# A change to a kernel

A Trainium2 kernel in Tile. Each change is traced through the code before it is run; then its result is given, and at the end why.

## The inputs

The reference program's inputs, by name, type and shape:

~~~text
L0_attn_u: float32 [2, 1024, 128]
L0_attn_W_in: float32 [772, 128]
L0_attn_conv_w: float32 [512, 4]
L0_attn_conv_b: float32 [512]
L0_attn_dt_bias: float32 [4]
L0_attn_A_log: float32 [4]
L0_attn_D: float32 [4]
L0_attn_norm_weight: float32 [256]
L0_attn_W_out: float32 [128, 256]
L0_ffn_w1: float32 [8, 128, 64]
L0_ffn_b1: float32 [8, 64]
L0_ffn_w2: float32 [8, 64, 128]
L0_ffn_b2: float32 [8, 128]
L0_ffn_centroids: float32 [8, 128]
L0_ffn_w_route: float32 [8, 128]
L1_attn_Wq: float32 [128, 128]
L1_attn_Wk: float32 [128, 128]
L1_attn_Wv: float32 [128, 128]
L1_attn_Wb: float32 [128]
L1_attn_ln_g: float32 [128]
L1_attn_ln_b: float32 [128]
L1_ffn_router_w: float32 [8, 128]
L1_ffn_experts_bias: float32 [8]
L1_ffn_w1: float32 [8, 128, 256]
L1_ffn_w3: float32 [8, 128, 256]
L1_ffn_w2: float32 [8, 256, 128]
L1_ffn_sw1: float32 [1, 128, 256]
L1_ffn_sw3: float32 [1, 128, 256]
L1_ffn_sw2: float32 [1, 256, 128]
L2_attn_ln_g: float32 [128]
L2_attn_ln_b: float32 [128]
L2_attn_w_qkv: float32 [128, 384]
L2_attn_b_qkv: float32 [384]
L2_attn_w_gate: float32 [128, 128]
L2_attn_b_gate: float32 [128]
L2_attn_w_proj: float32 [128, 128]
L2_attn_b_proj: float32 [128]
L2_ffn_norm1_w: float32 [128]
L2_ffn_Wq: float32 [128, 128]
L2_ffn_Wk: float32 [128, 32]
L2_ffn_Wv: float32 [128, 32]
L2_ffn_Wo: float32 [128, 128]
L2_ffn_norm2_w: float32 [128]
L2_ffn_router_w: float32 [128, 8]
L2_ffn_router_b: float32 [8]
L2_ffn_W1: float32 [8, 128, 512]
L2_ffn_b1: float32 [8, 512]
L2_ffn_W2: float32 [8, 128, 512]
L2_ffn_b2: float32 [8, 512]
L2_ffn_W3: float32 [8, 512, 128]
L2_ffn_b3: float32 [8, 128]
L3_attn_norm_w: float32 [128]
L3_attn_op_w: float32 [128, 128]
L3_attn_op_b: float32 [128]
L3_attn_f_in_w: float32 [514, 64]
L3_attn_f_conv_w: float32 [384, 4]
L3_attn_f_conv_b: float32 [384]
L3_attn_f_dt_bias: float32 [2]
L3_attn_f_A_log: float32 [2]
L3_attn_f_D: float32 [2]
L3_attn_f_gnorm_w: float32 [128]
L3_attn_f_outp_w: float32 [64, 128]
L3_attn_b_in_w: float32 [514, 64]
L3_attn_b_conv_w: float32 [384, 4]
L3_attn_b_conv_b: float32 [384]
L3_attn_b_dt_bias: float32 [2]
L3_attn_b_A_log: float32 [2]
L3_attn_b_D: float32 [2]
L3_attn_b_gnorm_w: float32 [128]
L3_attn_b_outp_w: float32 [64, 128]
L3_ffn_router_w: float32 [16, 128]
L3_ffn_router_bias: float32 [16]
L3_ffn_up_proj: float32 [16, 128, 64]
L3_ffn_gate_proj: float32 [16, 128, 64]
L3_ffn_down_proj: float32 [16, 64, 128]
L3_ffn_sh_gate: float32 [128, 128]
L3_ffn_sh_up: float32 [128, 128]
L3_ffn_sh_down: float32 [128, 128]
~~~

## The kernel

This version passes the check below. Parts that the changes do not touch are left out, as marked.

~~~python
from contextlib import ExitStack
import numpy as np
import concourse.bacc as bacc
import concourse.bass as bass
import concourse.tile as tile
from concourse import mybir
from concourse.bass_utils import run_bass_kernel_spmd
F32 = mybir.dt.float32
F32R = mybir.dt.float32r
I32 = mybir.dt.int32
AF = mybir.ActivationFunctionType
ALU = mybir.AluOpType
AX = mybir.AxisListType
PSUM = bass.MemoryType.PSUM
DRAM = bass.MemoryType.DRAM
P = 128
NB, SEQ = 2, 1024
T = NB * SEQ
NT = T // P
TPB = SEQ // P
G = 4
NG = NT // G
LATE = [b * NG // NB + n for n in range(NG // NB) for b in range(NB)]
# ... lines 24 to 29 left out
        self.parts, self.at, self.n = [], {}, 0
# ... lines 31 to 35 left out
        self.at[name] = (rows, self.n, dims)
# ... lines 37 to 42 left out
        self.t, self.at = t, pack.at
# ... lines 44 to 77 left out
def pack_l0(i):
# ... lines 79 to 91 left out
    k.add("wr", np.asarray(i["L0_ffn_w_route"]).T)
# ... lines 93 to 105 left out
def pack_l1(i):
# ... lines 107 to 112 left out
        same = row // (2 * b) == col // (2 * b)
# ... lines 114 to 120 left out
    k.add("wr", np.asarray(i["L1_ffn_router_w"]).T)
    k.add("br", rows_to_all(i["L1_ffn_experts_bias"]))
# ... lines 123 to 126 left out
def pack_l2(i):
# ... lines 128 to 136 left out
    half = P // 2
    theta = f(1.0) / f(10000.0) ** (np.arange(half, dtype=f) / f(half))
    ang = np.arange(SEQ, dtype=f)[:, None] * theta[None, :].astype(f)
    ang = ang.astype(f).reshape(TPB, P, half).transpose(1, 0, 2)
# ... lines 141 to 159 left out
    k.add("wr", i["L2_ffn_router_w"])
    k.add("br", rows_to_all(i["L2_ffn_router_b"]))
# ... lines 162 to 173 left out
def pack_l3(i):
# ... lines 175 to 190 left out
    k.add("wr", np.asarray(i["L3_ffn_router_w"]).T)
    k.add("br", rows_to_all(i["L3_ffn_router_bias"]))
# ... lines 193 to 213 left out
class Kern:
    def __init__(self, tc, c):
        self.tc, self.nc, self.c = tc, tc.nc, c
        self.turn = 0
        self.table, self.users = None, []
    def phase(self, name):
        table = self.nc.scalar.preload_act_table_set(name)
        for op in self.users or [self.table] * (self.table is not None):
            self.behind(table, op)
        self.table, self.users = table, []
    def act(self, out, in_, func, **kw):
        op = self.nc.scalar.activation(out, in_, func, **kw)
        if self.table is not None:
# ... lines 227 to 239 left out
    def copy(self, out, in_):
        self.turn += 1
        if self.turn % 2:
# ... lines 243 to 277 left out
    def normalise(self, pool, ps, x, xn, xT, xs=None, ms=None):
        for g in range(NG):
            mv, rs = self.moments(pool, lambda j: x[:, g * G + j, :], G, 1e-5, "ln")
            if ms is not None:
# ... lines 282 to 285 left out
            if xs is not None:
# ... lines 287 to 307 left out
    def top2(self, pool, lg, E):
# ... lines 309 to 311 left out
        cur, found = lg, []
# ... lines 313 to 327 left out
    def behind(self, op, first):
        self.tc.add_manual_dep(op.ins, first.ins.name, mybir.DependencyInfo(mybir.DependencyClass.NoSync, mybir.DependencyReason.SCHED_ONLY), reason="order")
# ... lines 330 to 341 left out
    def group_logits(self, ps, tag, lg, xT, g, w, bias, E):
        pl = ps.tile([P, G, E], F32, name="plg", tag=tag)
        for j in range(G):
            i = g * G + j
            self.mm(pl[:, j, :], xT[:, i * P : (i + 1) * P], w)
        self.nc.vector.tensor_add(grp(lg, g), pl, bias.unsqueeze(1).to_broadcast([P, G, E]))
    def logits(self, pool, ps, xT, w, bias, E):
# ... lines 349 to 351 left out
        lg = pool.tile([P, NT, E], F32, name="lg", tag="lg")
        self.nc.vector.tensor_add(lg, pl, bias.unsqueeze(1).to_broadcast([P, NT, E]))
        return lg
    def add_scaled(self, acc, i, out, w):
        self.nc.vector.scalar_tensor_tensor(acc[:, i, :], out, w, acc[:, i, :], ALU.mult, ALU.add)
class StateSpace:
    def __init__(self, K, pool, ps, parts):
        self.K, self.pool, self.ps, self.parts = K, pool, ps, parts
        for k, m in enumerate(parts):
            m["state"], m["halo"], m["front"], m["decay"], m["key"] = {}, {}, {}, {}, k
    def steps(self, dt):
        K, pool, ps, parts = self.K, self.pool, self.ps, self.parts
# ... lines 364 to 377 left out
        for k, m in enumerate(parts):
            na = m.get("rate")
            if na is None:
# ... lines 381 to 388 left out
    def stacked(self, units):
        K, ps = self.K, self.ps
# ... lines 391 to 393 left out
        for m, b, n in units:
# ... lines 395 to 397 left out
            l0 = (self.start(m, b, n) - b * TPB) * P
# ... lines 399 to 418 left out
    def front(self, units, busy=False):
        nc, K, ps = self.K.nc, self.K, self.ps
# ... lines 421 to 448 left out
        for (m, b, n), (_, xr, _, _, _) in zip(units, made):
            if n < TPB // G - 1:
# ... lines 451 to 461 left out
    def start(m, b, n):
        return b * TPB + (TPB // G - 1 - n if m["back"] else n) * G
    def decay(self, m, b, n, home, bufs, busy=False):
        K, ps = self.K, self.ps
# ... lines 466 to 472 left out
        bank = lambda name, shape=[P, W]: ps.tile(shape, F32, name=name, tag="ps")
# ... lines 474 to 493 left out
    def unit(self, m, b, n, busy=False):
        K, ps = self.K, self.ps
# ... lines 496 to 504 left out
        bank = lambda name, shape=[P, W]: ps.tile(shape, F32, name=name, tag="ps")
# ... lines 506 to 532 left out
        order = range(G - 1, -1, -1) if back else range(G)
        for a, j in enumerate(order):
            states.append((j, state))
            if n == TPB // G - 1 and a == G - 1:
# ... lines 537 to 540 left out
            for k in range(nx):
                if state is None:
                    nc.vector.tensor_copy(new[:, k, :], pst[:, k, :])
                    continue
                for h in range(2):
                    half = slice(64 * h, 64 * h + 64)
                    nc.vector.scalar_tensor_tensor(new[:, k, half], state[:, k, half], m["dec"][:, i0 + j, 2 * k + h : 2 * k + h + 1], pst[:, k, half], ALU.mult, ALU.add)
# ... lines 548 to 552 left out
        for k in range(nx):
            py = bank("py")
            for j in range(G):
                for h in range(2):
                    half = slice(64 * h, 64 * h + 64)
                    K.mm(py[half, j * P : (j + 1) * P], xdt[:, k, j, half], E[:, j, 2 * k + h, :])
            nc.vector.scalar_tensor_tensor(y[:, k, :], xs[:, k, :], m["D"][:, k : k + 1], py, ALU.mult, ALU.add)
            live = [(j, st) for j, st in states if st is not None]
# ... lines 561 to 582 left out
def together(*parts):
    live = list(parts)
    while live:
        live = [p for p in live if next(p, p) is not p]
def grp(a, g):
    return a[:, g * G : (g + 1) * G, :]
def layer0(K, x, xn, xT, w, e):
    nc, tc, c = K.nc, K.tc, K.c
    with ExitStack() as es:
        pa = es.enter_context(tc.tile_pool(name="a0", bufs=1))
        pf = es.enter_context(tc.tile_pool(name="f0", bufs=1))
        sa = es.enter_context(tc.tile_pool(name="sa0", bufs=5, space=PSUM))
        sf = es.enter_context(tc.tile_pool(name="sf0", bufs=3, space=PSUM))
        K.phase("sqrt_and_others")
        ms = pf.tile([P, NT], F32, name="ms")
        K.normalise(pf, sf, x, xn, xT, None, ms)
# ... lines 599 to 604 left out
        pcn = sf.tile([P, 8], F32, name="pcn", tag="ps")
        K.mm(pcn, cn, c["ident"][:8, :8])
        wr = pf.tile([P, 20], F32, name="wr")
        nc.vector.tensor_copy(wr[:, :8], pcn)
        nc.vector.tensor_copy(wr[:, 8:16], w["wr"])
        nc.vector.tensor_copy(wr[:, 16:], w["wdt"])
        pl = sf.tile([P, NT, 20], F32, name="pl", tag="ps")
        for i in range(NT):
            K.mm(pl[:, i, :], xT[:, i * P : (i + 1) * P], wr)
# ... lines 614 to 625 left out
        for n in range(TPB // G):
            space.front([(m, b, n) for b in range(NB)])
        K.phase("exp_and_others")
        space.steps(pl[:, :, 16:])
        together(*(space.decay(m, b, 0, pa, 2) for b in range(NB)))
# ... lines 631 to 634 left out
        lg = pf.tile(big, F32, name="lg")
        nc.vector.tensor_mul(lg, pl[:, :, :8], rn.unsqueeze(2).to_broadcast(big))
        nc.vector.tensor_add(lg, lg, pl[:, :, 8:16])
        m1, m2, _ = K.top2(pf, lg, 8)
        keep = pf.tile(big, F32, name="keep")
        gates = pf.tile(big, F32, name="gates")
        nc.vector.tensor_tensor(keep, lg, m2.unsqueeze(2).to_broadcast(big), ALU.is_ge)
        nc.vector.tensor_sub(gates, lg, m1.unsqueeze(2).to_broadcast(big))
# ... lines 643 to 659 left out
        def experts(g):
            pt = sf.tile([32, G, P], F32, name="pgt", tag="ps")
# ... lines 662 to 666 left out
            hT = []
            for k in range(4):
                ph = sf.tile([P, 512], F32, name="ph", tag="ps")
                K.mm(ph, e["w1"][:, k * P : (k + 1) * P], xT[:, g * 512 : (g + 1) * 512])
                hT.append(pf.tile([P, 512], F32, name="hT", bufs=6))
                K.act(hT[k], ph, AF.Gelu, bias=e["b1"][:, k : k + 1])
                pg = sf.tile([P, 512], F32, name="pg", tag="ps")
                K.mm(pg, spread[:, k * P : (k + 1) * P], gT.rearrange("p a b -> p (a b)"))
                nc.vector.tensor_mul(hT[k], hT[k], pg)
            po = sf.tile([P, G, P], F32, name="po", tag="ps")
            for j in range(G):
                for k in range(4):
                    K.mm(po[:, j, :], hT[k][:, j * P : (j + 1) * P], e["w2"][:, k, :], k == 0, False)
# ... lines 680 to 682 left out
        for n in range(TPB // G):
            if n:
                K.phase("exp_and_others")
                together(*(space.decay(m, b, n, pa, 2) for b in range(NB)))
                K.phase("gelu_and_others")
            together(*(space.unit(m, b, n) for b in range(NB)))
            for g in LATE[n * NB : n * NB + NB]:
# ... lines 690 to 695 left out
        K.table, K.users = None, []
def layer1(K, x, xn, xT, w, inp):
    nc, tc, c = K.nc, K.tc, K.c
    four = [P, G, P]
    with ExitStack() as es:
        pa = es.enter_context(tc.tile_pool(name="a1", bufs=1))
        pg = es.enter_context(tc.tile_pool(name="g1", bufs=1))
        pf = es.enter_context(tc.tile_pool(name="f1", bufs=1))
        sa = es.enter_context(tc.tile_pool(name="sa1", bufs=4, space=PSUM))
        sf = es.enter_context(tc.tile_pool(name="sf1", bufs=4, space=PSUM))
        K.normalise(pf, sf, x, xn, xT, inp["lists"][0])
        with tc.tile_pool(name="r1", bufs=1) as pr:
            m1, m2, hot = K.top2(pr, K.logits(pr, sf, xT, w["wr"], w["br"], 8), 8)
            d = Dispatch(K, pf, pr, sf, hot, 8, P, inp["lists"])
# ... lines 710 to 716 left out
        def block(n0):
# ... lines 718 to 729 left out
            pt = sf.tile([P, 2, P], F32, name="pxb", tag="ps")[:, :m, :]
# ... lines 731 to 734 left out
            pgt = sf.tile([P, 2, 2, P], F32, name="pgb", tag="ps")[:, :m]
            put = sf.tile([P, 2, 2, P], F32, name="pub", tag="ps")[:, :m]
# ... lines 737 to 744 left out
            po = sf.tile([P, 2, P], F32, name="pob", tag="ps")[:, :m, :]
# ... lines 746 to 758 left out
        def shared(g):
            rhs = xT[:, g * 512 : (g + 1) * 512]
            hT = pe.tile([P, 2, 512], F32, name="hT")
            for k in range(2):
                pgt = sf.tile([P, 512], F32, name="pgt", tag="ps")
                put = sf.tile([P, 512], F32, name="put", tag="ps")
# ... lines 765 to 768 left out
                nc.vector.tensor_mul(hT[:, k, :], sg, put)
            po = sf.tile(four, F32, name="po", tag="ps")
            for j in range(G):
                for k in range(2):
                    K.mm(po[:, j, :], hT[:, k, j * P : (j + 1) * P], t2[:, k, :], k == 0, k == 1)
# ... lines 774 to 866 left out
        S = [None] * NB
        def scan(t):
            for b in range(NB):
                i = b * TPB + t
# ... lines 871 to 881 left out
                if t < TPB - 1:
# ... lines 883 to 890 left out
        def close(g):
            mv, rs = K.moments(pg, lambda j: o[:, g * G + j, :], G, 1e-5, "lo", True)
            for j in range(G):
                i = g * G + j
                nc.vector.tensor_scalar(o[:, i, :], o[:, i, :], mv[:, j, 0:1], rs[:, j : j + 1], ALU.subtract, ALU.mult)
            nc.gpsimd.tensor_mul(grp(o, g), grp(o, g), w["g"].unsqueeze(1).to_broadcast(four))
            nc.gpsimd.tensor_add(grp(o, g), grp(o, g), w["b"].unsqueeze(1).to_broadcast(four))
        together(*(delta(g, b) for b, g in enumerate(LATE[:NB])))
        for n0 in range(0, d.n, 2):
            block(n0)
        for t in range(G):
            scan(t)
        together(*(delta(g, b) for b, g in enumerate(LATE[NB:])))
        for g in LATE[:NB]:
            close(g)
        for t in range(G, TPB):
            scan(t)
        for g in LATE[NB:]:
            close(g)
        for g in range(NG):
            shared(g)
        K.table, K.users = None, []
        for g in LATE:
            d.fetch(pe, acc, g, w12)
            K.act(grp(acc, g), grp(acc, g), AF.Silu)
            nc.vector.tensor_mul(grp(acc, g), grp(acc, g), grp(o, g))
            nc.vector.tensor_add(grp(x, g), grp(x, g), grp(acc, g))
def layer2(K, x, xn, xT, w, inp):
    nc, tc, c = K.nc, K.tc, K.c
    four = [P, G, P]
    flat = lambda a: a.rearrange("p a b -> p (a b)")
    with ExitStack() as es:
        keep = es.enter_context(tc.tile_pool(name="k2", bufs=1))
        s = keep.tile([P, NT, P], F32, name="s")
        h = keep.tile([P, NT, P], F32, name="h")
        hT = keep.tile([P, T], F32, name="hnT")
        rs = keep.tile([P, NT], F32, name="rs")
        lg = keep.tile([P, NT, 8], F32, name="lg")
        r2 = keep.tile([P, NT], F32, name="r2")
        normed = {}
        def norm(gs):
            for i in range(gs[0] * G, gs[-1] * G + G):
                K.sumsq(keep, rs[:, i : i + 1], h[:, i, :])
            at = slice(gs[0] * G, gs[-1] * G + G)
            K.powers(rs[:, at], rs[:, at], 1.0 / P, 1e-6)
            for g in gs:
                normed[g] = keep.tile(four, F32, name="hn", bufs=2)
                for j in range(G):
                    i = g * G + j
                    nc.vector.scalar_tensor_tensor(normed[g][:, j, :], h[:, i, :], rs[:, i : i + 1], w["n2"], ALU.mult, ALU.mult)
                nc.sync.dma_start(inp["lists"][0].rearrange("(i p) d -> p i d", p=P)[:, g * G : (g + 1) * G, :], normed[g])
        def hidden_columns(g, ps, tag):
            pt = ps.tile(four, F32, name="tp", tag=tag)
            for j in range(G):
                nc.tensor.transpose(pt[:, j, :], normed[g][:, j, :], c["ident"])
            K.copy(hT[:, g * G * P : (g + 1) * G * P], flat(pt))
        with ExitStack() as e1:
            pf = e1.enter_context(tc.tile_pool(name="f2", bufs=1))
            K.phase("sqrt_and_others")
            seqs = [Attention(K, pf, xn, w, h, b) for b in range(NB)]
            ms = keep.tile([P, NT], F32, name="ms")
            with tc.tile_pool(name="sn2", bufs=8, space=PSUM) as sn, tc.tile_pool(name="p2", bufs=1) as pp:
                n1 = w["n1"].rearrange("p (f two) -> p f two", two=2)
                turn = {}
                for n, a in (("cos", 0), ("sin", 0), ("cos", 1), ("sin", 1)):
                    turn[n, a] = pp.tile([P, TPB, 64], F32, name=f"{n}{a}")
                    nc.gpsimd.tensor_mul(turn[n, a], w[n], n1[:, :, a].unsqueeze(1).to_broadcast([P, TPB, 64]))
                K.normalise(pp, sn, x, xn, xT, None, ms)
                K.rsqrt(r2, ms, 1.0, 1e-5)
                for a in seqs:
                    a.prepare(pp, sn, ms, turn)
            for rate, log in inp["rates"]:
                nc.scalar.activation(rate, log, AF.Exp)
            pl = e1.enter_context(tc.tile_pool(name="l2", bufs=1))
            for a in seqs:
                a.loop = pl
            K.phase("natural_log_exp_and_others")
            with tc.manual_schedule(engines={mybir.EngineType.PE}):
                with ExitStack() as e3:
                    sm = e3.enter_context(tc.tile_pool(name="sm2", bufs=3, space=PSUM))
# ... lines 971 to 979 stand in the diff
        with ExitStack() as e2:
            pa = e2.enter_context(tc.tile_pool(name="a2", bufs=1))
# ... lines 982 to 991 stand in the diff
                w12 = K.pair_softmax(pf, K.lead(pf, m1, m2, d.last))
            pe = e2.enter_context(tc.tile_pool(name="e2", bufs=1))
            linear = linear_attention(K, pa, sa, xT, r2, w, s)
            turns = [0, 0, d.n // 2, d.n - 1]
            loaded = {}
            def load_rows(n):
                loaded[n] = pf.tile([P, 2, P], F32, name="xb", bufs=3)
                for r in range(2):
                    d.load(loaded[n][:, r, :], 2 * n + r)
            for n in range(d.n):
                for m in range(0 if n == 0 else n + 2, min(n + 3, d.n)):
                    load_rows(m)
                for _ in range(turns.count(n)):
                    next(linear)
                t = pf.tile([P, inp["rows"].shape[2]], F32, name="tw", bufs=3)
                d.weights(t, n, inp["rows"])
                xb = loaded.pop(n)
                pt = sf.tile([P, 2, P], F32, name="pxb", tag="ps")
                for r in range(2):
                    nc.tensor.transpose(pt[:, r, :], xb[:, r, :], c["ident"])
                xbT = pf.tile([P, 2 * P], F32, name="xbT", bufs=2)
                K.copy(xbT, flat(pt))
                hh = pe.tile([P, 4, 2 * P], F32, name="hh", bufs=2)
                for k0 in (0, 2):
                    p1 = sf.tile([P, 2, 2 * P], F32, name="p1", tag="ps")
                    p2 = sf.tile([P, 2, 2 * P], F32, name="p2", tag="ps")
                    for k in (k0, k0 + 1):
                        K.mm(p1[:, k - k0, :], t[:, k * P : (k + 1) * P], xbT)
                        K.mm(p2[:, k - k0, :], t[:, 512 + k * P : 512 + (k + 1) * P], xbT)
                        sg = pf.tile([P, 2 * P], F32, name="sg", bufs=3)
                        nc.scalar.activation(sg, p1[:, k - k0, :], AF.Silu, bias=t[:, 1536 + k : 1537 + k])
                        nc.vector.scalar_tensor_tensor(hh[:, k, :], p2[:, k - k0, :], t[:, 1540 + k : 1541 + k], sg, ALU.add, ALU.mult)
                po = sf.tile([P, 2, P], F32, name="po", tag="ps")
                for r in range(2):
                    for k in range(4):
                        K.mm(po[:, r, :], hh[:, k, r * P : (r + 1) * P], t[:, 1024 + k * P : 1024 + (k + 1) * P], k == 0, k == 3)
                yb = pf.tile([P, 2, P], F32, name="yb", bufs=3)
                nc.vector.tensor_add(yb, po, t[:, 1544:].unsqueeze(1).to_broadcast([P, 2, P]))
                for r in range(2):
                    d.store(yb[:, r, :], 2 * n + r)
            K.table, K.users = None, []
            for g in range(NG):
                d.fetch(pe, h, g, w12)
                K.act(grp(h, g), grp(h, g), AF.Silu)
                nc.vector.tensor_mul(grp(h, g), grp(h, g), grp(s, g))
                nc.vector.tensor_add(grp(x, g), grp(x, g), grp(h, g))
class Dispatch:
    def __init__(self, K, keep, pool, ps, chosen, E, R, lists, room=None):
        self.K, self.n, self.R, self.E = K, blocks_of(R, E), R, E
        self.xs, self.ys = lists
        self.out = []
        nc, tc, c = K.nc, K.tc, K.c
        big = [P, E, NT]
        flat = lambda a: a.rearrange("p a b -> p (a b)")
        turned = lambda a: a.rearrange("p e t -> p t e")
        tile = lambda n, shape, dt=F32: pool.tile(shape, dt, name="d" + n, tag="d" + n)
        less, ones, both = tile("lt", [P, P], F32R), tile("on", [P, P], F32R), tile("bo", big, F32R)
        nc.vector.tensor_scalar_mul(less, c["ge"], -1.0)
        nc.vector.tensor_copy(ones, c["ones"])
        nc.vector.tensor_add(turned(both), chosen[:, 0], chosen[:, 1])
        pr = ps.tile([P, 2, E, NT], F32, name="pr", tag="ps")
        K.mm(flat(pr[:, 0]), ones, flat(both))
        K.mm(flat(pr[:, 1]), less, flat(both))
        fresh = tile("fr", big)
        nc.gpsimd.memset(fresh, 1.0)
        nc.gpsimd.memset(fresh[:, :, 0], 0.0)
        cur = tile("cu", big)
        nc.vector.tensor_tensor_scan(flat(cur), flat(fresh), flat(pr[:, 0]), 0.0, ALU.mult, ALU.add)
        shape = [P, E, T // R]
        more = tile("mo", shape)
        marks = c["marks"].rearrange("p (a b) -> p a b", b=R // P)[:, :, 0]
        nc.vector.tensor_tensor(more, cur[:, :, NT - 1 :].to_broadcast(shape), marks.unsqueeze(1).to_broadcast(shape), ALU.is_gt)
        blocks, end, first = (tile(n, [P, E]) for n in ("bl", "en", "fi"))
        nc.vector.tensor_reduce(blocks, more, AX.X, ALU.add)
        nc.vector.tensor_tensor_scan(end, c["ones"][:, :E], blocks, 0.0, ALU.mult, ALU.add)
        nc.vector.tensor_sub(first, end, blocks)
        place = tile("pl", big)
        nc.vector.tensor_add(place, cur, pr[:, 1])
        nc.vector.scalar_tensor_tensor(place, first.unsqueeze(2).to_broadcast(big), float(R), place, ALU.mult, ALU.add)
        at, one = tile("at", [P, 2, NT]), tile("o", [P, 2, NT, E])
# ... lines 1072 to 1076 left out
        for n, (op, by) in (("hi", (ALU.logical_shift_right, 7)), ("lo", (ALU.bitwise_and, P - 1))):
# ... lines 1078 to 1083 left out
        (where, tag, bufs, most), (there, its, more) = room or ((pool, "dhh", 1, T), (pool, "dla", 2))
        assert 2 * NT * wide <= most
        hot = where.tile([P, 2 * NT, wide], F32R, name="dhh", tag=tag, bufs=bufs)
        pi = ps.tile([P, wide], F32, name="pinv", tag="ps")
        some = 4
        for a in range(0, 2 * NT, some):
            if a % NT == 0:
                half = slice(a, a + NT)
                shape = [P, NT, wide]
                h = hot[:, half]
                nc.vector.tensor_tensor(h, c["count"][:, :wide].unsqueeze(1).to_broadcast(shape), digits[0][:, half].unsqueeze(2).to_broadcast(shape), ALU.is_equal)
                nc.vector.tensor_mul(h, h.bitcast(F32), c["slot"][:, half].unsqueeze(2).to_broadcast(shape))
# ... lines 1096 to 1109 left out
        self.of = keep.tile([P, self.n], I32, name="dof")
# ... lines 1111 to 1124 left out
        slots = self.ys.rearrange("(k i p) d -> p k i d", k=2, p=P)
# ... lines 1126 to 1135 left out
def linear_attention(K, pa, sa, xT, r2, w, s):
# ... lines 1137 to 1146 left out
    for g in range(NG):
        first = g % (NG // NB) == 0
        kvs = nc.vector if g < NG // NB else nc.gpsimd
# ... lines 1150 to 1202 left out
                    nc.vector.tensor_add(new, sums, psum)
                sums = new
                state = pa.tile([P, 144], F32, name="state", tag="state", bufs=2)
                kvs.tensor_mul(state, sums, w["same"])
            nc.vector.tensor_scalar_add(nd[:, 128:], nd[:, 128:], 1e-5)
            nc.vector.reciprocal(nd[:, 128:], nd[:, 128:])
            nc.vector.tensor_mul(ao[:, j, :].rearrange("p (h m) -> p h m", m=8), nd[:, :128].rearrange("p (h m) -> p h m", m=8), nd[:, 128:].unsqueeze(2).to_broadcast([P, 16, 8]))
        pt = sa.tile(four, F32, name="pao", tag="ps")
        for j in range(G):
            nc.tensor.transpose(pt[:, j, :], ao[:, j, :], c["ident"])
        aT = two("aT", four)
        K.copy(aT, pt)
        pp = sa.tile(four, F32, name="pproj", tag="ps")
        for j in range(G):
            K.mm(pp[:, j, :], aT[:, j, :], w["wp"])
        nc.vector.tensor_add(grp(s, g), pp, w["bp"].unsqueeze(1).to_broadcast(four))
        yield
class Attention:
    def __init__(self, K, pf, xn, w, h, b):
        self.K, self.pf, self.xn, self.w, self.h, self.b = K, pf, xn, w, h, b
        self.mT, self.ao = {}, {}
    def parts(self, pp, dst, src, low):
        high = pp.tile([P, 512], F32R, name="high", tag="high", bufs=2)
        self.K.nc.scalar.copy(high, src)
        self.K.nc.vector.scalar_tensor_tensor(dst, high.bitcast(F32), low, src, ALU.mult, ALU.add)
    def prepare(self, pp, sc, ms, turn):
        K, pf, xn, w, b = self.K, self.pf, self.xn, self.w, self.b
        nc, c = K.nc, K.c
        four = [P, G, P]
        xrT = pp.tile([P, SEQ], F32, name="xrT", bufs=2)
        rs = pp.tile([P, TPB], F32, name="ars", bufs=2)
        for g in range(TPB // G):
            tiles = range(b * TPB + g * G, b * TPB + g * G + G)
            gr = rs[:, g * G : (g + 1) * G]
            K.rsqrt(gr, ms[:, tiles.start : tiles.stop], 1.0, 1e-6)
            xw = pp.tile(four, F32, name="xw", bufs=2)
            for j, i in enumerate(tiles):
                nc.scalar.activation(xw[:, j, :], xn[:, i, :], AF.Copy, scale=gr[:, j : j + 1])
            pair = xw.rearrange("p t (f two) -> p t f two", two=2)
            xe, xo = pair[:, :, :, 0], pair[:, :, :, 1]
            at = slice(g * G, g * G + G)
            cose, sine, coso, sino = (turn[n, a][:, at, :] for a in range(2) for n in ("cos", "sin"))
            xr = pp.tile(four, F32, name="xr", bufs=2)
            t2 = pp.tile([P, G, 64], F32, name="t2", bufs=2)
            t3 = pp.tile([P, G, 64], F32, name="t3", bufs=2)
            nc.gpsimd.tensor_mul(xr[:, :, :64], xe, cose)
            nc.gpsimd.tensor_mul(t2, xo, sino)
            nc.gpsimd.tensor_sub(xr[:, :, :64], xr[:, :, :64], t2)
            nc.gpsimd.tensor_mul(xr[:, :, 64:], xe, sine)
            nc.gpsimd.tensor_mul(t3, xo, coso)
            nc.gpsimd.tensor_add(xr[:, :, 64:], xr[:, :, 64:], t3)
            K.to_feature_major(sc, lambda i: xr[:, i % G, :], xrT, g)
        self.qT = qT = pf.tile([P, 4, SEQ], F32R, name="qT", bufs=2)
        self.kT = kT = pf.tile([P, SEQ], F32R, name="kT", bufs=2)
        self.va = va = pf.tile([P, TPB, 4, 32], F32, name="va", bufs=2)
        nc.gpsimd.memset(va, 0.0)
        nc.gpsimd.memset(va[:, :, :, 8], 1.0)
        for g in range(TPB // G):
            cols = slice(g * 512, (g + 1) * 512)
            pk = sc.tile([P, 512], F32, name="pk", tag="ps")
            K.mm(pk, w["wk"], xrT[:, cols])
            self.parts(pp, kT[:, cols], pk, w["klow"])
            for j in range(4):
                pq = sc.tile([P, 512], F32, name="pq", tag="ps")
                K.mm(pq, w["wq"][:, j, :], xrT[:, cols])
                self.parts(pp, qT[:, j, cols], pq, w["qlow"])
            pv = sc.tile([P, G, 32], F32, name="pv", tag="ps")
            for j in range(G):
                i = g * G + j
                K.mm(pv[:, j, :], xrT[:, i * P : (i + 1) * P], w["wv"])
            nc.vector.tensor_copy(va[:, g * G : (g + 1) * G, :, :8], pv.rearrange("p t (g d) -> p t g d", d=8))
    def banks(self, sb):
        out = [(sb * P, P, 0, 4, g, True) for g in range(4)]
        for a in range(0, sb * P, 512):
            m = min(512, sb * P - a)
            k = min(4, 1 << (512 // m).bit_length() - 1)
            out += [(a, m, j, k, g, False) for j in range(0, 4, k) for g in range(4)]
        return out
    def maxima(self, sb, shared, sm):
        K, pf, qT, kT = self.K, self.pf, self.qT, self.kT
# ... lines 1283 to 1289 stand in the diff
        def bank(a, m, j, k, g, masked):
            tile = []
            def mask():
                tile.append(sm.tile([P, 512], F32, name="pm", tag="pm"))
                K.mm(tile[0], shared["ident"], shared["nge"], True, False)
            def scores():
                if not masked:
                    tile.append(sm.tile([P, 512], F32, name="pm", tag="pm"))
                rows = slice(32 * g, 32 * g + 32)
                for jj in range(k):
                    K.mm(tile[0][:, jj * m : (jj + 1) * m], qT[rows, j + jj, now], kT[rows, a : a + m], not masked, jj == k - 1 or not masked)
                    yield
                nc.vector.tensor_reduce(mx[:, starts.index(a), g, j : j + k], tile[0][:, : k * m].rearrange("p (j m) -> p j m", m=m), AX.X, ALU.max)
            return (mask if masked else None), scores
        def largest():
            top = mx[:, 0]
            for n in range(1, len(starts)):
                new = pf.tile([P, 4, 4], F32, name="top", bufs=2)
                nc.vector.tensor_max(new, top, mx[:, n])
                top = new
            top = top.rearrange("p g j -> p j g")
            m = mp.rearrange("p j (g r) -> p j g r", r=32)
            nc.vector.tensor_scalar_mul(m[:, :, :, 0], top, -1.0)
            nc.vector.scalar_tensor_tensor(m[:, :, :, 1], top, -1.0, m[:, :, :, 0].bitcast(F32), ALU.mult, ALU.subtract)
        def turn():
            pt = sm.tile(four, F32, name="pmt", tag="pm")
            for j in range(4):
                K.mm(pt[:, j, :], mp[:, j, :], shared["ident"])
            self.mT[sb] = pf.tile(four, F32R, name="mT", bufs=4)
            nc.scalar.copy(self.mT[sb], pt)
        return [bank(*b) for b in banks if b[-1]], [bank(*b) for b in banks if not b[-1]], largest, turn
    def weights(self, sb, tb, shared, sc):
        K, qT, kT = self.K, self.qT, self.kT
        scale = float(np.float32(1.0) / np.sqrt(np.float32(8.0)))
        now = slice(sb * P, (sb + 1) * P)
        pair = [P, 2, 4, P]
        psc = [sc.tile(pair, F32, name="psc", tag="ps") for _ in range(2)]
        bank = lambda g: psc[g // 2][:, g % 2]
        rows = lambda g: slice(32 * g, 32 * g + 32)
        if tb == sb:
            for g in range(4):
                K.mm(bank(g), shared["ident"], shared["nle"], True, False)
        yield
        for g in range(4):
            K.mm(bank(g), kT[rows(g), tb * P : (tb + 1) * P], qT[rows(g), :, now], tb < sb, False)
        for g in range(4):
            K.mm(bank(g), shared["ones"][rows(g), :], self.mT[sb][rows(g), :, :], False, True)
        self.pr = []
        for ps in psc:
            pr = self.loop.tile(pair, F32, name="pr", bufs=4)
            K.act(pr, ps, AF.Exp, scale=scale)
            self.pr += [pr[:, 0], pr[:, 1]]
    def values(self, sb, tb, prs, so):
        if tb == 0:
            self.po = so.tile([P, 4, P], F32, name="pat", tag="pat")
        for g, pr in enumerate(prs):
            self.K.mm(self.po[32 * g : 32 * g + 32], self.va[:, tb, g, :], pr, tb == 0, tb == sb)
        if tb == sb:
            self.ao[sb] = self.loop.tile([P, 4, P], F32, name="ao", bufs=3)
            self.K.copy(self.ao[sb], self.po)
    def close(self, sb, sm):
        K, pf, w = self.K, self.pf, self.w
        nc, c = K.nc, K.c
        i = self.b * TPB + sb
        at = pf.tile([P, P], F32, name="at", bufs=2)
        aT = pf.tile([P, P], F32, name="aT", bufs=2)
        def first():
            pt = sm.tile([P, G, P], F32, name="pat2", tag="pm")
            for j in range(4):
                nc.tensor.transpose(pt[:, j, :], self.ao[sb][:, j, :], c["ident"])
            hv = pt.rearrange("p j (g r) -> p g j r", r=32)
            rec = pf.tile([P, 4, 4], F32, name="rec", bufs=2)
            nc.vector.reciprocal(rec, hv[:, :, :, 8])
            nc.vector.tensor_mul(at.rearrange("p (g j d) -> p g j d", j=4, d=8), hv[:, :, :, :8], rec.unsqueeze(3).to_broadcast([P, 4, 4, 8]))
        def second():
            pt = sm.tile([P, P], F32, name="patT", tag="pm")
            nc.tensor.transpose(pt, at, c["ident"])
            nc.scalar.copy(aT, pt)
        def third():
            ph = sm.tile([P, P], F32, name="pho", tag="pm")
            K.mm(ph, aT, w["wo"])
            nc.vector.tensor_add(self.h[:, i, :], ph, self.xn[:, i, :])
        return first, second, third
def softmax_attention(K, pf, sm, sc, so, seqs, fill):
    nc, c = K.nc, K.c
    four = [P, G, P]
    shared = {n: pf.tile(s, F32R, name=n + "R") for n, s in (("ident", [P, P]), ("ones", [P, P]), ("nge", four), ("nle", four))}
    nc.vector.tensor_copy(shared["ident"], c["ident"])
    nc.vector.tensor_copy(shared["ones"], c["ones"])
    for n in ("nge", "nle"):
        nc.vector.tensor_copy(shared[n], seqs[0].w[n].unsqueeze(1).to_broadcast(four))
# ... lines 1381 to 1387 stand in the diff
    for n, (b, sb) in enumerate(tiles):
        plan.append(dict(zip(("masked", "plain", "largest", "turn"), seqs[b].maxima(sb, shared, sm))))
        plan[-1]["due"] = first[n] - (2 if n < 3 else 3)
    later = {}
    for s, part in fill:
        later.setdefault(s, []).append(part)
    def take(kind, s, most):
        want = left = 0
        for p in plan:
            left += len(p[kind])
            if left:
                want = max(want, -(-left // max(1, p["due"] - s + 1)))
        out = []
        while len(out) < min(want, most):
            p = next(p for p in plan if p[kind])
            out.append(p[kind].pop(0))
        for n, p in enumerate(plan):
            if p["largest"] and not p["masked"] and not p["plain"]:
                ready.append((n, p))
        return out
    ready = []
    def run(parts):
        for t in parts:
            if isinstance(t, dict):
                t["turn"]()
                t["turn"] = None
            else:
                t()
    def whole(units):
        for full, _ in units:
            if full:
                full()
    def rows(units):
        live = [r() for _, r in units]
        while live:
# ... lines 1423 to 1430 stand in the diff
        ready.clear()
    def phase(units):
        for a in range(0, len(units), 3):
            whole(units[a : a + 3])
            rows(units[a : a + 3])
    for s in range(-4, 0):
        run(later.pop(s, ()))
        phase(take("masked", s, 99))
        phase(take("plain", s, 99))
        finish(s)
    last = None
    for s, (b, sb, tb) in enumerate(steps):
        A = seqs[b]
        before = take("masked", s, 3)
        after = take("plain", s, 6)
        run(later.pop(s, ()))
        room = 3 - len(before)
        extra = after[3:]
        after = after[:3]
        before += extra[:room]
        after += extra[room:]
        whole(before)
        w = A.weights(sb, tb, shared, sc)
        next(w)
        rows(before)
        next(w, None)
        rows(after[:3])
        rows(after[3:])
        finish(s)
        if last:
            last()
        def last(A=A, s=s, sb=sb, tb=tb, prs=A.pr):
            A.values(sb, tb, prs, so)
            if tb == sb:
                for n, part in enumerate(A.close(sb, sm)):
                    later.setdefault(s + 3 + n, []).append(part)
    last()
    for s in sorted(later):
        run(later[s])
def layer3(K, x, xn, xT, w, inp, out):
    nc, tc, c = K.nc, K.tc, K.c
    four = [P, G, P]
    with ExitStack() as es:
        pa = es.enter_context(tc.tile_pool(name="a3", bufs=1))
        pf = es.enter_context(tc.tile_pool(name="f3", bufs=1))
        sa = es.enter_context(tc.tile_pool(name="sa3", bufs=4, space=PSUM))
        sf = es.enter_context(tc.tile_pool(name="sf3", bufs=3, space=PSUM))
        K.phase("sqrt_and_others")
        t3 = tc.tile_pool(name="t3", bufs=1)
        tmp = t3.__enter__()
        w3 = inp["load"](tmp)
        X = [pa.tile([P, NB, SEQ + 2], F32, name=f"X{d}") for d in "fb"]
        nc.gpsimd.memset(X[0][:, :, :3], 0.0)
        nc.gpsimd.memset(X[1][:, :, SEQ - 1 :], 0.0)
        wst = []
        for n, dr in enumerate("fb"):
            wst.append(pa.tile([P, 2, 384], F32, name=dr + "wst"))
            nc.gpsimd.tensor_mul(wst[n], w3[dr + "cw"], w3[dr + "wx"].unsqueeze(1).to_broadcast([P, 2, 384]))
            nc.vector.tensor_scalar_mul(wst[n], wst[n], w3[dr + "n"])
        wz = pa.tile([P, P], F32, name="wzn")
        nc.vector.tensor_scalar_mul(wz, w["wz"], w["nw"])
        wr = pa.tile([P, 20], F32, name="wrn")
        nc.vector.tensor_copy(wr[:, :16], w["wr"])
        nc.vector.tensor_scalar_mul(wr[:, 16:], w["wdt"], w["nw"])
        rs = pa.tile([P, NT], F32, name="ars")
        pl = sf.tile([P, NT, 20], F32, name="plg", tag="ps")
        for g in range(NG):
            mv, r = K.moments(pf, lambda j: x[:, g * G + j, :], G, 1e-5, "ln")
            for j in range(G):
                i = g * G + j
                nc.vector.tensor_scalar(xn[:, i, :], x[:, i, :], mv[:, j, 0:1], r[:, j : j + 1], ALU.subtract, ALU.mult)
            gr = rs[:, g * G : (g + 1) * G]
            K.mean_squares(gr, mv, r)
            K.rsqrt(gr, gr, 1.0, 1e-5)
            xw = tmp.tile([P, G, 192], F32, name="xw", bufs=2)
            for j in range(G):
                i = g * G + j
                nc.scalar.activation(xw[:, j, :P], xn[:, i, :], AF.Copy, scale=rs[:, i : i + 1])
            nc.gpsimd.tensor_copy(xw[:, :, P:], xw[:, :, :64])
            K.to_feature_major(sf, lambda i: xn[:, i, :], xT, g)
            b, l0 = g * G // TPB, g * G % TPB * P
# ... lines 1512 to 1525 left out
            for i in range(g * G, g * G + G):
                K.mm(pl[:, i, :], xT[:, i * P : (i + 1) * P], wr)
        t3.__exit__(None, None, None)
        we = inp["experts"](pf)
        with tc.tile_pool(name="r3", bufs=1) as pr:
            lg = pr.tile([P, NT, 16], F32, name="lg")
            nc.vector.tensor_add(lg, pl[:, :, :16], w["br"].unsqueeze(1).to_broadcast([P, NT, 16]))
            m1, m2, hot = K.top2(pr, lg, 16)
# ... lines 1534 to 1540 left out
        s0 = xn
        for g in range(NG):
            nc.gpsimd.tensor_add(grp(s0, g), grp(xn, g), w["opb"].unsqueeze(1).to_broadcast(four))
        def gated(i, po, r):
            nc.vector.scalar_tensor_tensor(s0[:, i, :], po, r, s0[:, i, :], ALU.mult, ALU.add)
# ... lines 1546 to 1554 left out
        pairs = [[(m, b, n) for m in parts] for b in range(NB) for n in range(TPB // G)]
# ... lines 1556 to 1566 left out
        for g in range(NG):
            pt = sf.tile([16, G, P], F32, name="pgt", tag="ps")
            for j in range(G):
                nc.tensor.transpose(pt[:, j, :], weights[:, g * G + j, :], c["ident"])
            gT = pf.tile([P, 512], F32, name="hT", bufs=4)[:16]
# ... lines 1572 to 1578 left out
        def experts(g):
# ... lines 1580 to 1586 left out
            po = sf.tile([P, 512], F32, name="psh", tag="po", bufs=1)
            for k in range(9):
                wg, wu, wd = (we["gate"][:, k, :], we["up"][:, k, :], we["down"][:, k, :]) if k < 8 else (w["sg"], w["su"], w["sd"])
                pgt = sf.tile([P, 512], F32, name="pgt", tag="ps")
                put = sf.tile([P, 512], F32, name="put", tag="ps")
                K.mm(pgt, wg, rhs)
                K.mm(put, wu, rhs)
                hT = pf.tile([P, 512], F32, name="hT", bufs=4)
                K.act(hT, pgt, AF.Silu)
                nc.vector.tensor_mul(hT, hT, put)
                if k < 8:
                    nc.gpsimd.tensor_mul(hT, hT, gb[k // 2][:, k % 2, :])
                K.mm(po, wd, hT, k == 0, k == 8)
# ... lines 1600 to 1603 left out
        for g in range(NG):
            together(experts(g))
        for g in range(NG):
            pt = sf.tile(four, F32, name="pacc", tag="ps")
# ... lines 1608 to 1610 left out
            nc.vector.tensor_mul(grp(s0, g), grp(s0, g), pt)
            nc.vector.tensor_add(grp(x, g), grp(x, g), grp(s0, g))
            nc.sync.dma_start(out[:, g * G : (g + 1) * G, :], grp(x, g))
def build(tc, io, packs):
    nc = tc.nc
    with ExitStack() as ctx:
# ... lines 1617 to 1619 left out
        for g in range(NG):
# ... lines 1621 to 1623 left out
        def load(into, n, by=nc.scalar):
# ... lines 1625 to 1627 left out
        K = Kern(tc, load(pool, "c"))
# ... lines 1629 to 1632 left out
        with tc.tile_pool(name="const0", bufs=1) as pool0:
# ... lines 1634 to 1639 left out
        with tc.tile_pool(name="const2", bufs=1) as pool0:
# ... lines 1641 to 1645 left out
def kernel(**inputs):
# ... lines 1647 to 1655 left out
    io["out"] = nc.dram_tensor("out", (NB, SEQ, P), F32, kind="ExternalOutput").ap()
# ... lines 1657 to 1660 left out
~~~

## The check

Each version is built for the chip and then run in the instruction-level simulator with its race detector on. The run must end, and the outputs must be finite and agree with the reference within bounds. A version can fail by a data race, a semaphore race, a deadlock, NaN or inf, wrong values, a read of memory that it has not written, or a refusal by the build. The simulator fills memory that was never written with NaN and refuses most reads of bytes that still belong to an earlier tile. Tile gives a tile its slot at its first write; tiles of one tag take their slots in the order in which the code first writes them, while other ready work may be reordered; a deadlock over slots is found when the kernel is built.

## Change 1, to the kernel above

~~~diff
--- before.py
+++ after.py
@@ -971,9 +971,9 @@
                     sc = e3.enter_context(tc.tile_pool(name="sc2", bufs=2, space=PSUM))
                     so = e3.enter_context(tc.tile_pool(name="so2", bufs=1, space=PSUM))
                     half = TPB * (TPB + 1) // 2
-                    mid = half + G * (G + 1) // 2
-                    routed = [(half + 6, lambda: norm([0, 1])), (mid + 6, lambda: norm([2]))]
-                    for g, s0 in ((0, half + 9), (1, half + 11), (2, mid + 9)):
+                    mid = TPB * (TPB + 1) - G * (G + 1) // 2
+                    routed = [(half + 6, lambda: norm([0, 1])), (mid + 6, lambda: norm([3]))]
+                    for g, s0 in ((0, half + 9), (1, half + 11), (3, mid + 9)):
                         routed.append((s0, lambda g=g: hidden_columns(g, sm, "pm")))
                         routed.append((s0 + 3, lambda g=g: K.group_logits(sm, "pm", lg, hT, g, w["wr"], w["br"], 8)))
                     softmax_attention(K, pf, sm, sc, so, seqs, routed)
@@ -982,10 +982,10 @@
             pf = e2.enter_context(tc.tile_pool(name="m2", bufs=1))
             sa = e2.enter_context(tc.tile_pool(name="sa2", bufs=3, space=PSUM))
             sf = e2.enter_context(tc.tile_pool(name="sf2", bufs=5, space=PSUM))
-            norm([NG - 1])
+            norm([2])
             K.table, K.users = None, []
-            hidden_columns(NG - 1, sf, "ps")
-            K.group_logits(sf, "ps", lg, hT, NG - 1, w["wr"], w["br"], 8)
+            hidden_columns(2, sf, "ps")
+            K.group_logits(sf, "ps", lg, hT, 2, w["wr"], w["br"], 8)
             with tc.tile_pool(name="r2", bufs=1) as pr:
                 m1, m2, hot = K.top2(pr, lg, 8)
                 d = Dispatch(K, pf, pr, sf, hot, 8, 2 * P, inp["lists"])
@@ -1283,7 +1283,7 @@
         nc = K.nc
         four = [P, G, P]
         now = slice(sb * P, (sb + 1) * P)
-        mp = shared["mp"][(self.b * TPB + sb) % 4]
+        mp = shared["mp"][shared["order"].index((self.b, sb)) % 4]
         banks = self.banks(sb)
         starts = sorted({a for a, *_ in banks})
         mx = pf.tile([P, len(starts), 4, 4], F32, name=f"mx{len(starts)}", bufs=3)
@@ -1381,7 +1381,7 @@
     shared["mp"] = [pf.tile(four, F32R, name=f"mp{n}") for n in range(4)]
     for t in shared["mp"]:
         nc.vector.memset(t.bitcast(F32), 0.0)
-    tiles = [(b, sb) for b in range(NB) for sb in range(TPB)]
+    tiles = shared["order"] = [(b, TPB - 1 - n if b else n) for b in range(NB) for n in range(TPB)]
     steps = [(b, sb, tb) for b, sb in tiles for tb in range(sb + 1)]
     first = [steps.index((b, sb, 0)) for b, sb in tiles]
     plan = []
@@ -1423,8 +1423,7 @@
             live = [r for r in live if next(r, r) is not r]
     def finish(s):
         for n, p in ready:
-            if p["largest"]:
-                assert n < 4 or plan[n - 4]["turn"] is None
+            if p["largest"] and (n < 4 or plan[n - 4]["turn"] is None):
                 p["largest"]()
                 p["largest"] = None
                 later.setdefault(max(s + 1, first[n] - 1), []).append(p)
~~~

### Trace

1. The hunks in order.
 (a) `mid` becomes 8*9 - 10 = 62. `norm([3])` is due at step 68, `hidden_columns(3)` at 71 and its logits at 74.
 (b) Group 2 is now normalised after the loop, with tag "ps" of `sf`.
 (c) `mp` is picked by position in `shared["order"]`, mod 4.
 (d) `tiles` runs b=0 with sb 0..7, then b=1 with sb 7..0. `steps`, `first`, `due` and the order of the plan follow from it.
 (e) The assert in `finish` becomes a condition that can skip an entry.
 The tags `mx1`, `mx2`, `mx3`, `mT` and `pm` are touched through the new order.

2. Step numbers. Tile n has sb+1 steps. `first` for n=0..15 is 0, 1, 3, 6, 10, 15, 21, 28, 36, 44, 51, 57, 62, 66, 69, 71. `due` (minus 2 for n<3, else minus 3) is -2, -1, 1, 3, 7, 12, 18, 25, 33, 41, 48, 54, 59, 63, 66, 68.

3. Does `norm([3])` read `h` rows before they are written? Group 3 is b=1, sb 4..7, and its last step is 61. `last` of step 61 is called during step 62 but with s=61 bound, so the closes go to 64, 65 and 66, and `third` writes `h` at 66. `norm([3])` runs at 68. Closed.

4. Are late parts lost? The last step is 71. Keys 72 to 76 are run by `for s in sorted(later): run(later[s])`, which follows the final `last()`. That covers the group 3 logits at 74 and the close of sb=0 at 76. Group 2 (b=1, sb 0..3) then has all its `h` rows before `norm([2])` in hunk (b). `normed` has two buffers: 0 and 1 are read by `hidden_columns` at 45 and 47, before 3 is written at 68. Every group of `lg` is still written once. Closed.

5. `mp` indexing: `shared["order"]` is set before the plan loop calls `maxima`, so the name exists. Position n mod 4 means that tile n shares with n-4. The condition in (e) asks that `turn` of n-4 is None before `largest` overwrites `mp`. An entry that is skipped leaves `ready` at `ready.clear()`, but the next `take` appends it again because `p["largest"]` is still set. A double append is stopped by `if p["largest"]`. Closed as to `mp`.

6. Why would the old assert now fail, that is, how far ahead does `take` run? For masked units there are 4 per tile, and `want = max(want, -(-left // max(1, p["due"] - s + 1)))` is at least 1 while any remain.
 At s=-4: 4/3, 8/4, 12/6 and 16/8 give 2. It stays 2 through s=3, giving 16 units done (n=0..3).
 At s=4: 4/4 gives 1, and later values also round to 1. So after step s there are s+13 units done.
 Therefore n=11 has its masked units at 32..35, n=12 at 36..39, n=13 at 40..43, n=14 at 44..47 and n=15 at 48..51. This is far ahead of their due steps.

7. Plain units per tile, from `banks`: sb=0 has 0; sb=1: m=128, k=4, 4 units; sb=2: k=2, 8; sb=3: m=384, k=1, 16; sb=4: 16; sb=5: 16+4=20; sb=6: 16+8=24; sb=7: 16+16=32.
 Cumulative over n=0..15: 0, 4, 12, 28, 44, 64, 88, 120, 152, 176, 196, 212, 228, 236, 240, 240.
 At s=-4, 120/30 and 152/38 both give 4, and no other quotient exceeds 4. The rate stays 4 through s=33, giving 152.
 At s=34: 24/8=3, 44/15 gives 3, 60/21 gives 3, 76/26 gives 3. So the rate is 3: 182 after step 43, 197 after 48, 212 after 53.
 Thus `largest` of n=11 (sb=4) cannot be issued before `finish(53)`.

8. What does the masked run-ahead hold? `mx = pf.tile(..., name=f"mx{len(starts)}", bufs=3)`, with its first write in `nc.vector.tensor_reduce(mx[:, starts.index(a), ...` at the end of `scores`. One start belongs to sb=0, two to sb=1..4, three to sb=5..7.
 The `mx3` tiles are n=5, 6, 7, 8, 9, 10. n=8 first writes at 20 and needs n=5's slot; `largest` of 5 comes by 12. n=9 at 24 needs 6 (by 18); n=10 at 28 needs 7 (by 25). Closed.
 The `mx1` tiles are n=0 and 15: two tiles, three slots. Closed.
 The `mx2` tiles are n=1, 2, 3, 4, 11, 12, 13, 14. n=11, 12 and 13 take slots from 2, 3 and 4, all released long before. n=14 (sb=1) first writes at step 44 and needs the slot of n=11, which is held until `largest` of n=11 at step 53.

9. Can the schedule pass the blocked reduce? Each masked unit of n=14 first writes a `pm` tile on the PE, and only its blocked reduce reads that tile. `sm` has bufs=3 for tag `pm`.
 Step 44 blocks g=0, step 45 g=1, step 46 g=2. `whole(before)` has written their masks, and none of these slots can be given back before `mx` of n=14 has a slot.
 Meanwhile `largest` of n=11 needs plain units issued through step 53, each needing its own `pm` slot.
 At the plain units of step 46 all three `pm` slots are held; at the latest the fourth mask at step 47 finds none.
 VectorE work may be reordered, but tiles of one tag are first written in code order and `tc.manual_schedule(engines={mybir.EngineType.PE})` keeps the PE in written order. The PE therefore waits for a `pm` slot, the slot for the reduce, the reduce for `mx2`, that for `largest` of n=11, and that for later PE matmuls. The cycle closes.

10. Does the conclusion depend on the tag being the name? If all `mx` tiles shared one tag with three slots, n=11 at step 32 would need n=8's slot, whose plain units end at step 33. n=12 at 36 would need n=9's, which end at 41, with masks at 36..39 filling the three `pm` slots. That too is a cycle.
 In the earlier ascending order, n=12 was the last two-start tile and needed n=9 (whose units end at step 27) at step 33, so the run-ahead did not meet it.

11. Remaining places: `mT` has four buffers. `turn` of n is run at `max(s + 1, first[n] - 1)`, so transposes stay near their use, and the new condition holds n=15 until the turn of n=11 at about 56. This is brief and moot after step 9.

12. Weighing: the row order, `mp` and the tail of `later` hold up. The `mx2` ring of three does not: n=14's masked reduces come nine steps before `largest` of n=11 releases the slot, and three `pm` banks cannot carry the wait. It is fixed by code order, so it should appear on every schedule, as a deadlock over slots found at the build.

Verdict before the run: it deadlocks (chance of passing: 4 in 100).

### Result

The version deadlocked.

~~~text
DeadlockException: Deadlock detected!
Tile mx2_4546 (needed by I-6668, InstTensorReduce from kernel.py::1302) is waiting for a slot of tag 'mx2' (without tag= or offset=, a tile's tag is its name) of pool 'f2' (bufs=3); all of that tag's slots are held by mx2_4543, mx2_4544, mx2_4545.
Tile pm_6768 (needed by I-6769, InstMatmult from kernel.py::247) is waiting for a slot of tag 'pm' (without tag= or offset=, a tile's tag is its name) of pool 'sm2' (bufs=3); all of that tag's slots are held by pm_6660, pm_6704, pm_6747.
If the tiles on a line above must be live at the same time, raise bufs= for their tag or give some of them another tag.
  line 1656, in kernel: with tile.TileContext(nc, schedule_with_timeline_sim=True) as tc:
~~~

## Trying a fix

Step 9 found it: `mx2_4546` is n=14, and `mx2_4543`, `mx2_4544`, `mx2_4545` are n=11, 12, 13. The `pm` slots of `pm_6660`, `pm_6704`, `pm_6747` are those its blocked reduces keep. Four tiles overlap, so tag `mx2` needs a fourth slot.

~~~diff
--- before.py
+++ after.py
@@ -1287,5 +1287,5 @@
         banks = self.banks(sb)
         starts = sorted({a for a, *_ in banks})
-        mx = pf.tile([P, len(starts), 4, 4], F32, name=f"mx{len(starts)}", bufs=3)
+        mx = pf.tile([P, len(starts), 4, 4], F32, name=f"mx{len(starts)}", bufs=4 if len(starts) == 2 else 3)
         def bank(a, m, j, k, g, masked):
             tile = []
~~~

With four slots, n=11 to 14 take those of n=1 to 4, all reduced by step 7, so no masked reduce waits and `pm` keeps turning. Tags `mx1` and `mx3` already fit three slots. The cost is 128 bytes per partition in `f2`, a small risk because the space total rests on left-out lines. Turns at `first[n] - 1` and the rings `mT`, `ao` and `at` come out in order for the short last tiles. Chance of passing: 88 in 100.

The patched version passed the check.

The run passed, which confirms that a fourth `mx2` slot is enough; the patched version was not run on a chip. The patch cures the fault for the check and keeps the whole change, adding no order between instructions. It gives up 128 bytes per partition in `f2`. The run shows that the build accepts that space, which the forecast could not total because lines are left out. The printed code shows no second ring to mend.

## Why change 1 failed

The deciding rule comes from the message: a tile without `tag=` or `offset=` uses its name as tag, and a full tag makes the first write of the next tile wait. In the passing ascending order, entry 12 reuses entry 9's slot. Entry 9's plain units end by step 26 and its masked ones by step 27, before entry 12 first writes at step 33.

On a chip. The build stops while the instructions are being ordered, so no program exists and nothing reaches a chip.

The trace in hindsight. Steps 6 to 9 decided it, and they hold: recounting `first`, `due`, the plain totals 152 and 212 and both rates gives the same numbers.

Step 9 took from the bare name `tc.manual_schedule(engines={mybir.EngineType.PE})` that the PE keeps written order; no printed line defines it. Step 10's open doubt is settled, because the message says that without `tag=` or `offset=` a tile's tag is its name. Its variant with one shared tag was not run.

No second fault was named. The patched version passes with the new `finish` condition, the `mp` index and the late `norm` steps unchanged, so the simulator found no fault in them.

To carry over. When a change reorders work that a look-ahead planner issues, recount for each tag how many tiles are first written before the oldest is released. Then check whether a blocked reader also holds the PSUM slots that the releasing work needs.
